# A change to a kernel

A Trainium2 kernel in raw Bass. Each change is traced through the code before it is run; then its result is given, and at the end why.

## The inputs

From the reference program:

~~~python
kernel_name = 'mk_xattn_ffn_d1_seqx_r4_2ed512'
~~~

The reference program's inputs, by name, type and shape:

~~~text
x: float32 [128, 128, 256]
ctx_1024: float32 [128, 128, 256]
L0_xattn_Wq: float32 [256, 256]
L0_xattn_Wk: float32 [256, 256]
L0_xattn_Wv: float32 [256, 256]
L0_xattn_Wo: float32 [256, 256]
L0_ffn_shared_up: float32 [2, 128, 256]
L0_ffn_shared_down: float32 [2, 256, 128]
L0_ffn_routed_up: float32 [16, 128, 256]
L0_ffn_routed_down: float32 [16, 256, 128]
L0_ffn_router_w: float32 [16, 256]
~~~

## The kernel

This version passes the check below. Parts that the changes do not touch are left out, as marked.

~~~python
import concourse.bass as bass
from concourse import mybir
from contextlib import ExitStack
F32 = mybir.dt.float32
F32R = mybir.dt.float32r
BF16 = mybir.dt.bfloat16
I32 = mybir.dt.int32
ALU = mybir.AluOpType
ACT = mybir.ActivationFunctionType
AX = mybir.AxisListType
P = 128
B, S, E = 128, 128, 256
KC = E // P
NH, HD = 16, 16
GT = 4
G = B // GT
T = GT * P
NSH, NRT, TOPK, EH = 2, 16, 4, 128
NX = NSH + NRT
HW = 2 * HD
SCALE = 1.0 / HD ** 0.5
EPS = 1e-5
CAP = B * S
ROWS = NRT * CAP
RT = 512
NT = B * S * TOPK // RT + NRT
NU = NT + G
ATT_BANKS = {"S": [0, 1, 2, 3], "K0": [4], "K1": [6], "Q0": [4], "Q1": [6], "VA": [4], "VB": [6], "PV": [5], "OTR": [7],
             "MT": [5], "OT": [7], "XT": [1, 2], "XT2": [1, 2], "RL": [1], "RX": [2], "RK": [1], "OP": [0], "ST": [4, 5, 6, 7]}
FFN_BANKS = {"TR": lambda n: [0, 1], "U": lambda n: [2 + n % 2], "DN": lambda n: [4 + 2 * (n % 2), 5 + 2 * (n % 2)]}
def attention_steps():
    out = [("LN1", 0), ("XT", 0), ("K0", 0), ("K1", 0), ("Q0", 0), ("Q1", 0), ("VA", 0), ("VB", 0), ("VA", 1), ("VB", 1),
           ("LN1", 1), ("XT", 1), ("S", 0), ("MT", 0), ("ST", 0)]
    for n in range(B):
        g, i = divmod(n, GT)
        first, second, third, after = {
            0: (("K0", g + 1), ("K1", g + 1), ("RK", g - 2), [("R2", g - 2)]),
            1: (("Q0", g + 1), ("Q1", g + 1), ("XT2", g - 1), [("LN1", g + 2)]),
            2: (("VA", 2 * g + 2), ("VB", 2 * g + 2), ("RL", g - 1), []),
            3: (("VA", 2 * g + 3), ("VB", 2 * g + 3), ("XT", g + 2), [("LN2", g), ("R1", g - 1), ("WS", g)])}[i]
        s = TOPK * (n - 2 * GT - 1)
        out += [("S", n + 1), ("SC", s), first, ("PV", n), ("SC", s + 1)]
        if i == 3:
            out.append(("RX", g - 1))
        out += [second, ("OTR", n), ("MT", n + 1), ("OT", n),
                ("SC", s + 2), third, ("OP", n), ("SC", s + 3), ("ST", n + 1)]
        out += after
    g = G
    out += [("RK", g - 2), ("R2", g - 2), ("XT2", g - 1), ("RL", g - 1), ("RX", g - 1), ("R1", g - 1), ("RK", g - 1), ("R2", g - 1)]
    out += [("SC", k) for k in range(TOPK * (B - 2 * GT - 1), TOPK * B)]
    last = {"SC": TOPK * B, "S": B, "MT": B, "ST": B, "VA": 2 * G, "VB": 2 * G}
    return [(name, n) for name, n in out if 0 <= n < last.get(name, B if name in ("PV", "OTR", "OT", "OP") else G)]
def ffn_steps():
    out, up = [("WC", 0), ("WC", 1), ("TR", 0), ("TR", 1)], 0
    for t in range(NU + 1):
        if t < NU:
            for _ in range(1 if t < NT else NSH):
                out.append(("U", up))
                up += 1
        if t + 2 < NT:
            out.append(("WC", t + 2))
        if t + 2 < NU:
            out.append(("TR", t + 2))
        if t > 0:
            out.append(("DN", t - 1))
            if t % 4 == 0 and t // 4 <= G:
                out.append(("IX", t // 4 - 1))
        if t > NT:
            out.append(("SUM", t - 1 - NT))
    return out
ATT = attention_steps()
FFN = ffn_steps()
UPS = NT + NSH * G
def ordinals():
    count, seen = [0] * 8, {}
    for steps, banks in ((ATT, lambda name, n: ATT_BANKS.get(name, [])),
                         (FFN, lambda name, n: FFN_BANKS[name](n) if name in FFN_BANKS else [])):
        for name, n in steps:
            for b in banks(name, n):
                count[b] += 1
                seen[b, name, n] = count[b]
    return seen
NTH = ordinals()
def program(nc, x, ctx_t, wq, wk, wv, wo, wall_in, rw, out):
    es = ExitStack()
    with es:
        def sem(name):
            return es.enter_context(nc.semaphore(name))
        def sb(name, shape, dt=F32):
            return es.enter_context(nc.sbuf_tensor(name, shape, dt))
        xs = nc.dram_tensor("xs", (ROWS, E), F32).ap()
        ys = nc.dram_tensor("ys", (NT * RT, E), F32).ap()
        x2d = nc.dram_tensor("x2d", (B * S, E), F32).ap()
        yd = nc.dram_tensor("yd", (B * S, E), F32).ap()
        td = nc.dram_tensor("td", (P, 4), I32).ap()
        ident = sb("ident", [P, P])
        idx = sb("idx", [P, B, TOPK], I32)
        base0 = sb("base0", [P, NRT])
        keys_of = sb("keys_of", [P, B, TOPK])
        gw = sb("gw", [P, B, TOPK])
        flat = sb("flat", [1, 4 * P], I32)
        wall = sb("wall", [P, NRT, 2, 2, E], F32R)
        wsh = sb("wsh", [P, NSH, 2, E])
        early = ExitStack()
        def sa(name, shape, dt=F32):
            return early.enter_context(nc.sbuf_tensor(name, shape, dt))
        wqs, wks, wvs, wos = (sa(k, [P, KC, E]) for k in ("wqs", "wks", "wvs", "wos"))
        wr = sa("wr", [P, KC, 2 * NRT])
        lt = sa("lt", [P, P])
# ... lines 110 to 116 left out
        cg = [sa(f"cg{k}", [P, KC, T]) for k in range(2)]
        xb = [sa(f"xb{k}", [P, GT, E]) for k in range(4)]
        xn = sa("xn", [P, GT, E])
        xt = sa("xt", [P, KC, T])
# ... lines 121 to 129 left out
        o = sa("o", [P, NH, HD])
        ot = sa("ot", [P, KC, P])
        x2 = [sa(f"xn2_{k}", [P, GT, E]) for k in range(4)]
        t32 = sa("t32", [P, KC, T])
# ... lines 134 to 137 left out
        rsum, rrec = sa("rsum", [P, GT]), sa("rrec", [P, GT])
        prob = [sa(f"prob{k}", [P, GT, NRT + TOPK]) for k in range(2)]
        top = sa("top", [P, GT, 8])
        rest = sa("rest", [P, GT, NRT + TOPK])
        gm = [sa(f"gm{k}", [P, GT + 1, NRT], BF16) for k in range(2)]
        key = sa("key", [P, GT, NRT])
        pk = sa("pk", [P, GT, 8])
        eq = sa("eq", [P, GT, TOPK, NRT])
        early.close()
        late = ExitStack()
        def sc(name, shape, dt=F32):
            return late.enter_context(nc.sbuf_tensor(name, shape, dt))
# ... lines 150 to 154 left out
        tab = sc("tab", [P, 4], I32)
        first, last, reach, skip = (sc(k, [P, NRT]) for k in ("first", "last", "reach", "skip"))
        thr, step = sc("thr", [P, 2, NRT]), sc("step", [P, 2, NRT])
        over = sc("over", [P, GT * TOPK, 2 * NRT])
        shift = sc("shift", [P, GT * TOPK])
        xr = [sc(f"xr{k}", [P, GT, E]) for k in range(3)]
        wt = [sc(f"wt{k}", [P, 2, 2, E], F32R) for k in range(3)]
# ... lines 162 to 167 left out
        yo = [sc(f"yo{k}", [P, GT, E]) for k in range(2)]
        gb = [sc(f"gb{k}", [P, GT, TOPK, E]) for k in range(2)]
        yr = [sc(f"yr{k}", [P, GT, E]) for k in range(2)]
        ob = yo
        late.close()
        banks = [es.enter_context(nc.psum_tensor(f"A{b}", [P, 512], F32)) for b in range(8)]
        w_in, ctx_in, x_in = sem("w_in"), [sem(f"ctx_in{k}") for k in range(2)], [sem(f"x_in{k}") for k in range(2)]
        const_pool, const_dve, const_set, pool_set = sem("const_pool"), sem("const_dve"), sem("const_set"), sem("pool_set")
        fill = [sem(f"fill{b}") for b in range(8)]
        drain = [sem(f"drain{b}") for b in range(8)]
        ln1_st, ln1_mv, ln1_ve, ln1_rs, xn_ready = sem("ln1_st"), sem("ln1_mv"), sem("ln1_ve"), sem("ln1_rs"), sem("xn_ready")
        m_hi, m_lo = sem("m_hi"), sem("m_lo")
# ... lines 180 to 195 left out
        def wait(eng, s, v):
            if v > 0:
                eng.wait_ge(s, v)
        def wait_filled(eng, b, stg, n):
            eng.wait_ge(fill[b], NTH[b, stg, n])
        def wait_drained(eng, b, stg, n):
            eng.wait_ge(drain[b], NTH[b, stg, n])
        def wait_free(eng, b, stg, n):
            wait(eng, drain[b], NTH[b, stg, n] - 1)
        def run(steps, parts):
            for name, n in steps:
                if name in parts:
                    parts[name](n)
        def block_rows(table_, off):
            return table_[bass.ds(off, RT), :].rearrange("(p q) e -> p q e", q=GT)
        def token_rows(table_, g):
            return table_[g * T:(g + 1) * T, :].rearrange("(i s) e -> s i e", i=GT)
        @block.sync
        def _(sp):
            def load_x(g):
                sp.dma_start(xb[g % 4][:, :, :], x[g * GT:(g + 1) * GT, :, :].rearrange("b s e -> s b e"))\
                    .then_inc(x_in[g % 2], 16)
            def load_ctx(g):
                sp.dma_start(cg[g % 2][:, :, :], ctx_t[:, g * T:(g + 1) * T].rearrange("(c p) t -> p c t", p=P))\
                    .then_inc(ctx_in[g % 2], 16)
            def LN1(g):
                if g < 2:
                    return
                wait(sp, y_kept[g % 4], 16 * (g // 4))
                load_x(g)
            def VB(n):
                g, k = divmod(n, 2)
                if k == 1 and g + 2 < G:
                    wait_filled(sp, 6, "VB", n)
                    load_ctx(g + 2)
            def LN2(g):
                sp.wait_ge(y_ready, GT * (g + 1))
                sp.dma_start(token_rows(yd, g), xb[g % 4][:, :, :]).then_inc(y_kept[g % 4], 16)
                sp.wait_ge(xn2_ready, GT * (g + 1))
                sp.dma_start(token_rows(x2d, g), x2[g % 4][:, :, :]).then_inc(x2_kept[g % 4], 16)
            def WS(g):
                if g + 2 < NRT:
                    sp.wait_ge(stage_done, g + 1)
                    load_weights(g + 2)
            def load_weights(r):
                sp.dma_start(stage[r % 2][:, :, :, :], wall_in[:, NSH + r:NSH + r + 1, :, :]).then_inc(stage_in[r % 2], 16)
            load_x(0)
            load_ctx(0)
            for dst, src in ((wks, wk), (wqs, wq), (wvs, wv), (wos, wo)):
                sp.dma_start(dst[:, :, :], src.rearrange("(c p) n -> p c n", p=P)).then_inc(w_in, 16)
            sp.dma_start(wr[:, :, 0:NRT], rw.rearrange("(c p) r -> p c r", p=P)).then_inc(w_in, 16)
# ... lines 247 to 252 left out
            for e in range(NRT):
                sp.dma_start(block_rows(xs, e * CAP), x2[3][:, :, :]).then_inc(zeroed, 16)
            run(ATT, {"LN1": LN1, "VB": VB, "LN2": LN2, "WS": WS})
            def load_y(g):
                sp.dma_start(yr[g % 2][:, :, :], token_rows(yd, g)).then_inc(yr_in[g % 2], 16)
            def load_unit(t):
                if t < NT:
                    k = 4 * (t % P) + t // P
                    off = sp.value_load(flat[0:1, k:k + 1], min_val=0, max_val=ROWS - RT)
                    sp.dma_start(xr[t % 3][:, :, :], block_rows(xs, off)).then_inc(xr_in[t % 3], 16)
                else:
                    g = t - NT
                    sp.dma_start(xr[t % 3][:, :, :], token_rows(x2d, g)).then_inc(xr_in[t % 3], 16)
                    if g < 2:
                        load_y(g)
# ... lines 268 to 274 left out
            def DN(t):
                if t < NT:
                    for k, b in enumerate(FFN_BANKS["DN"](t)):
                        wait_drained(sp, b, "DN", t)
                    sp.dma_start(block_rows(ys, t * RT), yo[t % 2][:, :, :]).then_inc(kept[t % 2], 16)
            def TR(t):
                if t + 3 < NU:
                    wait_filled(sp, 1, "TR", t)
                    load_unit(t + 3)
            def SUM(g):
                sp.wait_ge(add_done, 16 * (g + 1))
                for b in FFN_BANKS["DN"](NT + g):
                    wait_drained(sp, b, "DN", NT + g)
                sp.dma_start(token_rows(out, g), ob[g % 2][:, :, :]).then_inc(stored[g % 2], 16)
                if g + 2 < G:
                    load_y(g + 2)
# ... lines 291 to 294 left out
        def _(pe):
            mm, tr = nc.tensor.matmul, nc.tensor.transpose
            def project(b, w, c, src, cols=slice(0, T)):
                for k in range(KC):
                    ins = mm(banks[b][:, :], w[:, k, c * P:(c + 1) * P], src[:, k, cols], start=k == 0, stop=k == KC - 1)
                ins.then_inc(fill[b], 1)
            def K0(g):
                pe.wait_ge(ctx_in[g % 2], 16 * (g // 2 + 1))
                wait_free(pe, 4, "K0", g)
                project(4, wks, 0, cg[g % 2])
            def K1(g):
                wait_free(pe, 6, "K1", g)
                project(6, wks, 1, cg[g % 2])
            def Q0(g):
                wait_drained(pe, 1, "XT", g)
                wait_drained(pe, 2, "XT", g)
                wait_free(pe, 4, "Q0", g)
                project(4, wqs, 0, xt)
            def Q1(g):
                wait_free(pe, 6, "Q1", g)
                project(6, wqs, 1, xt)
            def values(n, half, b, stg):
                g, k = divmod(n, 2)
                i = 2 * k + half
                wait_free(pe, b, stg, n)
                for c in range(KC):
                    ins = mm(banks[b][:, 0:E], cg[g % 2][:, c, i * P:(i + 1) * P], wvs[:, c, :], start=c == 0, stop=c == KC - 1)
                ins.then_inc(fill[b], 1)
            def VA(n):
                values(n, 0, 4, "VA")
            def VB(n):
                values(n, 1, 6, "VB")
            def XT(g):
                wait_free(pe, 1, "XT", g)
                wait_free(pe, 2, "XT", g)
                for i in range(GT):
                    pe.wait_ge(xn_ready, g * GT + i + 1)
                    for c in range(KC):
                        ins = tr(banks[1 + c][:, i * P:(i + 1) * P], xn[:, i, c * P:(c + 1) * P], ident[:, :])
                        if i == GT - 1:
                            ins.then_inc(fill[1 + c], 1)
            def Sc(n):
                g, i = divmod(n, GT)
                if i == 0:
                    wait_drained(pe, 4, "K0", g)
                    wait_drained(pe, 6, "K1", g)
                    wait_drained(pe, 4, "Q0", g)
                    wait_drained(pe, 6, "Q1", g)
                for b in range(4):
                    wait_free(pe, b, "S", n)
                for c in range(KC):
                    for b in range(4):
                        rows = slice(32 * b, 32 * b + 32)
                        ins = mm(banks[b][:, c * 2 * P:(c + 1) * 2 * P], qt[g % 2][rows, c, i * P:(i + 1) * P],
                                 km[g % 2][rows, c, i, :, :].rearrange("p e n -> p (e n)"), start=True, stop=True)
                        if c == KC - 1:
                            ins.then_inc(fill[b], 1)
            def MT(n):
                pe.wait_ge(m_lo, n + 1)
                wait_free(pe, 5, "MT", n)
                tr(banks[5][:, 0:P], ms[n % 2][:, :, :].rearrange("p b k -> p (b k)"), ident[:, :])\
                    .then_inc(fill[5], 1)
            def ST(n):
                g, i = divmod(n, GT)
                wait_drained(pe, 5, "MT", n)
                for b in range(4):
                    wait_free(pe, 4 + b, "ST", n)
                for r in range(4):
                    c, e = divmod(r, 2)
                    for b in range(4):
                        rows = slice(32 * b, 32 * b + 32)
                        mm(banks[4 + b][:, r * P:(r + 1) * P], km[g % 2][rows, c, i, e, :], qt[g % 2][rows, c, i * P:(i + 1) * P],
                           start=True, stop=False)
                    for b in range(4):
                        rows = slice(32 * b, 32 * b + 32)
                        ins = mm(banks[4 + b][:, r * P:(r + 1) * P], sel[rows, r, :], mt[n % 2][rows, :], start=False, stop=True)
                        if r == 3:
                            ins.then_inc(fill[4 + b], 1)
            def PV(n):
                g, i = divmod(n, GT)
                stg = "VA" if i % 2 == 0 else "VB"
                wait_drained(pe, 4 if i % 2 == 0 else 6, stg, 2 * g + i // 2)
                wait_free(pe, 5, "PV", n)
                for b in range(4):
                    wait_drained(pe, 4 + b, "ST", n)
                    for q in range(4):
                        h = 4 * b + q
                        ins = mm(banks[5][32 * q:32 * q + 32, b * P:(b + 1) * P], vp[g % 2][:, i, h, :], pr[:, h, :],
                                 start=True, stop=True)
                ins.then_inc(fill[5], 1)
            def OTR(n):
                wait_drained(pe, 5, "PV", n)
                wait_free(pe, 7, "OTR", n)
                for b in range(4):
                    ins = tr(banks[7][:, b * P:(b + 1) * P], osb[:, b, :], ident[:, :])
                ins.then_inc(fill[7], 1)
            def OT(n):
                wait_drained(pe, 7, "OTR", n)
                flat = o[:, :, :].rearrange("p h d -> p (h d)")
                for c in range(KC):
                    ins = tr(banks[7][:, c * P:(c + 1) * P], flat[:, c * P:(c + 1) * P], ident[:, :])
                ins.then_inc(fill[7], 1)
            def OP(n):
                wait_drained(pe, 7, "OT", n)
                wait_free(pe, 0, "OP", n)
                for c in range(KC):
                    ins = mm(banks[0][:, 0:E], ot[:, c, :], wos[:, c, :], start=c == 0, stop=c == KC - 1)
                ins.then_inc(fill[0], 1)
            def XT2(g):
                wait_free(pe, 1, "XT2", g)
                wait_free(pe, 2, "XT2", g)
                for i in range(GT):
                    pe.wait_ge(xn2_ready, g * GT + i + 1)
                    for c in range(KC):
                        ins = tr(banks[1 + c][:, i * P:(i + 1) * P], x2[g % 4][:, i, c * P:(c + 1) * P], ident[:, :])
                        if i == GT - 1:
                            ins.then_inc(fill[1 + c], 1)
            def RL(g):
                wait_drained(pe, 1, "XT2", g)
                wait_drained(pe, 2, "XT2", g)
                wait_free(pe, 1, "RL", g)
                for c in range(KC):
                    for i in range(GT):
                        ins = mm(banks[1][32 * i:32 * i + 32, 0:P], wr[:, c, :], t32[:, c, i * P:(i + 1) * P],
                                 start=c == 0, stop=c == KC - 1)
                ins.then_inc(fill[1], 1)
            def RX(g):
                wait_drained(pe, 1, "RL", g)
                wait_free(pe, 2, "RX", g)
                tr(banks[2][:, 0:P], lt[:, :], ident[:, :]).then_inc(fill[2], 1)
            def RK(g):
                pe.wait_ge(r_mask, g + 1)
                wait_free(pe, 1, "RK", g)
                m = gm[g % 2]
                mm(banks[1][:, 0:(GT + 1) * NRT], lowb[:, :], m[:, :, :].rearrange("p i r -> p (i r)"), start=True, stop=False)
                for i in range(GT):
                    ins = mm(banks[1][:, (i + 1) * NRT:(GT + 1) * NRT], oneb[:, :],
                             m[:, i:i + 1, :].broadcast_to([P, GT - i, NRT]), start=False, stop=i == GT - 1)
                ins.then_inc(fill[1], 1)
            pe.wait_ge(const_pool, 3)
            pe.wait_ge(const_set, 1)
            pe.wait_ge(w_in, 96)
            run(ATT, {"K0": K0, "K1": K1, "Q0": Q0, "Q1": Q1, "VA": VA, "VB": VB, "XT": XT, "S": Sc, "MT": MT, "ST": ST,
                      "PV": PV, "OTR": OTR, "OT": OT, "OP": OP, "XT2": XT2, "RL": RL, "RX": RX, "RK": RK})
            def TR(t):
                pe.wait_ge(xr_in[t % 3], 16 * (t // 3 + 1))
                for c in range(KC):
                    wait_free(pe, c, "TR", t)
                for c in range(KC):
                    for q in range(GT):
                        ins = tr(banks[c][:, q * P:(q + 1) * P], xr[t % 3][:, q, c * P:(c + 1) * P], ident[:, :])
                    ins.then_inc(fill[c], 1)
            def U(r):
                t = r if r < NT else NT + (r - NT) // NSH
# ... lines 449 to 460 left out
                for k, (wgt, m) in enumerate(passes):
                    ins = mm(banks[b][:, :], wgt, m, start=k == 0, stop=k == len(passes) - 1)
                ins.then_inc(fill[b], 1)
            def DN(t):
                ups = [t] if t < NT else [NT + NSH * (t - NT) + k for k in range(NSH)]
# ... lines 466 to 473 left out
                for q in range(GT):
# ... lines 475 to 481 left out
                    for k, (h, w) in enumerate(passes):
                        ins = mm(dst, h, w, start=k == 0, stop=k == len(passes) - 1)
                    if q % 2 == 1:
                        ins.then_inc(fill[own[q // 2]], 1)
            run(FFN, {"TR": TR, "U": U, "DN": DN})
        @block.scalar
        def _(act_e):
            ac = nc.scalar.activation
            def keys(g, c, b, stg):
                wait_filled(act_e, b, stg, g)
                src = banks[b][:, :].rearrange("p (i t) -> p i t", i=GT)
                for e in range(2):
                    ins = ac(km[g % 2][:, c, :, e, :], src, ACT.Copy, scale=mask[:, e:e + 1])
                ins.then_inc(drain[b], 1)
            def K0(g):
                keys(g, 0, 4, "K0")
            def K1(g):
                keys(g, 1, 6, "K1")
            def Q0(g):
                wait_filled(act_e, 4, "Q0", g)
                ac(qt[g % 2][:, 0, :], banks[4][:, :], ACT.Copy).then_inc(drain[4], 1)
            def Q1(g):
                wait_filled(act_e, 6, "Q1", g)
                ac(qt[g % 2][:, 1, :], banks[6][:, :], ACT.Copy).then_inc(drain[6], 1)
            def XT(g):
                for c in range(KC):
                    wait_filled(act_e, 1 + c, "XT", g)
                    ac(xt[:, c, :], banks[1 + c][:, :], ACT.Copy).then_inc(drain[1 + c], 1)
            def XT2(g):
                for c in range(KC):
                    wait_filled(act_e, 1 + c, "XT2", g)
                    ac(t32[:, c, :], banks[1 + c][:, :], ACT.Copy).then_inc(drain[1 + c], 1)
            def ST(n):
                for b in range(4):
                    wait_filled(act_e, 4 + b, "ST", n)
                    ac(pr[:, 4 * b:4 * b + 4, :].rearrange("p h s -> p (h s)"), banks[4 + b][:, :], ACT.Exp, scale=SCALE)\
                        .then_inc(drain[4 + b], 1)
            def PV(n):
                wait_filled(act_e, 5, "PV", n)
                ac(osb[:, :, :].rearrange("p b s -> p (b s)"), banks[5][:, :], ACT.Copy).then_inc(drain[5], 1)
            def OT(n):
                wait_filled(act_e, 7, "OT", n)
                ac(ot[:, :, :].rearrange("p c s -> p (c s)"), banks[7][:, 0:E], ACT.Copy).then_inc(drain[7], 1)
            def RL(g):
                wait_filled(act_e, 1, "RL", g)
                ac(lt[:, :], banks[1][:, 0:P], ACT.Copy).then_inc(drain[1], 1)
            def R1(g):
                wait_drained(act_e, 2, "RX", g)
                wait(act_e, r1, 6 * g)
                ac(ex[:, :, :], ls[:, :, :], ACT.Exp).then_inc(r_exp, 1)
            act_e.wait_ge(const_set, 1)
            run(ATT, {"K0": K0, "K1": K1, "Q0": Q0, "Q1": Q1, "XT": XT, "XT2": XT2, "ST": ST, "PV": PV, "OT": OT, "RL": RL,
                      "R1": R1})
            def TR(t):
                for c in range(KC):
                    wait_filled(act_e, c, "TR", t)
                    if t < NT:
                        ac(xh[t % 2][:, c, :], banks[c][:, :], ACT.Copy).then_inc(x_hi, 1)
                    else:
                        ac(xf[t % 2][:, c, :], banks[c][:, :], ACT.Copy).then_inc(drain[c], 1)
            def U(r):
                wait_filled(act_e, 2 + r % 2, "U", r)
                if r >= 4:
                    act_e.wait_ge(h_lo, min(r - 3, NT))
                ac(act[:, r % 4, :], banks[2 + r % 2][:, :], ACT.Gelu).then_inc(drain[2 + r % 2], 1)
            def DN(t):
                if t < NT:
                    b = FFN_BANKS["DN"](t)[0]
                    wait_filled(act_e, b, "DN", t)
                    wait(act_e, kept[t % 2], 16 * (t // 2))
                    ac(yo[t % 2][:, 0:2, :].rearrange("p q e -> p (q e)"), banks[b][:, :], ACT.Copy).then_inc(drain[b], 1)
            run(FFN, {"TR": TR, "U": U, "DN": DN})
        @block.vector
        def _(dve):
            v = nc.vector
            v.memset(neg_half[:, :], -0.5)
            for k in range(2):
                v.memset(vp[k][:, :, :, :].rearrange("p i h w -> p (i h w)"), 0.0).then_inc(const_dve, 1)
                v.memset(ms[k][:, :, :].rearrange("p b k -> p (b k)"), 0.0)
                v.memset(gm[k][:, :, :], 0.0)
                for j in range(TOPK):
                    v.memset(prob[k][:, :, NRT + j:NRT + j + 1], -1.0 - j)
            v.memset(oneb[:, :], 1.0)
# ... lines 565 to 575 left out
            v.tensor_copy(lowb[:, :], lower[:, :])
            v.tensor_copy(sel[:, :, :], sel32[:, :, :]).then_inc(const_set, 1)
            def LN1(g):
                dve.wait_ge(x_in[g % 2], 16 * (g // 2 + 1))
                for i in range(GT):
                    ins = v.bn_stats(st1[:, i, :], xb[g % 4][:, i, :])
                ins.then_inc(ln1_st, 1)
                dve.wait_ge(ln1_st, g + 1)
                wait(dve, xn_ready, GT * g)
                for i in range(GT):
                    ins = v.bn_aggr(mv1[:, i, :], st1[:, i, :])
                ins.then_inc(ln1_mv, 1)
            def values(n, half, b, stg):
                g, k = divmod(n, 2)
                wait_filled(dve, b, stg, n)
                v.tensor_copy(vp[g % 2][:, 2 * k + half, :, 0:HD], banks[b][:, 0:E].rearrange("p (h d) -> p h d", h=NH))\
                    .then_inc(drain[b], 1)
            def VA(n):
                values(n, 0, 4, "VA")
            def VB(n):
                values(n, 1, 6, "VB")
            def Sc(n):
                for b in range(4):
                    wait_filled(dve, b, "S", n)
                    v.reduce_max(ms[n % 2][:, b, 0:4], banks[b][:, :].rearrange("p (h t) -> p h t", h=4), AX.X)\
                        .then_inc(drain[b], 1)
                for b in range(4):
                    wait_drained(dve, b, "S", n)
                m4 = ms[n % 2][:, :, 0:4]
                bf = mb[:, :].rearrange("p (b r) -> p b r", b=4)
                v.tensor_copy(bf, m4).then_inc(m_hi, 1)
                dve.wait_ge(m_hi, n + 1)
                v.tensor_tensor(ms[n % 2][:, :, 4:8], m4, bf, ALU.subtract).then_inc(m_lo, 1)
            def OTR(n):
                wait_filled(dve, 7, "OTR", n)
                src = banks[7][:, :].rearrange("p (h w) -> p h w", h=NH)
                v.reciprocal(rd[:, :], src[:, :, HD]).then_inc(rd_ready, 1)
                dve.wait_ge(rd_ready, n + 1)
                v.tensor_tensor(o[:, :, :], src[:, :, 0:HD], rd[:, :].unsqueeze(2).broadcast_to([P, NH, HD]), ALU.mult)\
                    .then_inc(drain[7], 1)
            def MT(n):
                wait_filled(dve, 5, "MT", n)
                v.tensor_copy(mt[n % 2][:, :], banks[5][:, 0:P]).then_inc(drain[5], 1)
            def OP(n):
                g, i = divmod(n, GT)
                wait_filled(dve, 0, "OP", n)
                v.tensor_tensor(xb[g % 4][:, i, :], banks[0][:, 0:E], xb[g % 4][:, i, :], ALU.add).then_inc(drain[0], 1)
                wait_drained(dve, 0, "OP", n)
                v.bn_stats(st2[:, i, :], xb[g % 4][:, i, :]).then_inc(y_ready, 1)
            def LN2(g):
                dve.wait_ge(y_ready, GT * (g + 1))
                wait(dve, xn2_ready, GT * g)
                for i in range(GT):
                    ins = v.bn_aggr(mv2[:, i, :], st2[:, i, :])
                ins.then_inc(ln2_mv, 1)
            def RX(g):
                lg = banks[2][:, 0:P].rearrange("p (i r) -> p i r", i=GT)[:, :, 0:NRT]
                wait_filled(dve, 2, "RX", g)
                v.reduce_max(lmax[:, :], lg, AX.X).then_inc(r_max, 1)
                dve.wait_ge(r_max, g + 1)
                v.tensor_tensor(ls[:, :, :], lg, lmax[:, :].unsqueeze(2).broadcast_to([P, GT, NRT]), ALU.subtract)\
                    .then_inc(drain[2], 1)
            def R1(g):
                done = [6 * g]
                def link(ins):
                    done[0] += 1
                    ins.then_inc(r1, 1)
                    dve.wait_ge(r1, done[0])
                pb = prob[g % 2]
                dve.wait_ge(r_exp, g + 1)
                link(v.reduce_sum(rsum[:, :], ex[:, :, :], AX.X))
                link(v.reciprocal(rrec[:, :], rsum[:, :]))
                link(v.tensor_tensor(pb[:, :, 0:NRT], ex[:, :, :], rrec[:, :].unsqueeze(2).broadcast_to([P, GT, NRT]), ALU.mult))
                for i in range(GT):
                    ins = v.max(top[:, i, :], pb[:, i, 0:NRT])
                link(ins)
                link(v.tensor_copy(top[:, :, TOPK:8], pb[:, :, NRT:NRT + TOPK]))
                for i in range(GT):
                    ins = v.match_replace(rest[:, i, :], top[:, i, :], pb[:, i, :], -9.0)
                link(ins)
                v.tensor_scalar(gm[g % 2][:, 0:GT, :], rest[:, :, 0:NRT], 0.0, None, ALU.is_lt).then_inc(r_mask, 1)
            def R2(g):
                done = [6 * g]
                def link(ins):
                    done[0] += 1
                    ins.then_inc(r2, 1)
                    dve.wait_ge(r2, done[0])
                wait_filled(dve, 1, "RK", g)
                rk = banks[1][:, 0:(GT + 1) * NRT].rearrange("p (i r) -> p i r", i=GT + 1)
                link(v.tensor_tensor(key[:, :, :], rk[:, 0:GT, :], base[:, :].unsqueeze(1).broadcast_to([P, GT, NRT]), ALU.add))
                v.tensor_tensor(base[:, :], rk[:, GT, :], base[:, :], ALU.add).then_inc(drain[1], 1)
                link(v.tensor_tensor(key[:, :, :], key[:, :, :], gm[g % 2][:, 0:GT, :], ALU.mult))
                for i in range(GT):
                    ins = v.max(pk[:, i, :], key[:, i, :])
                link(ins)
                v.tensor_scalar(idx[:, g * GT:(g + 1) * GT, :], pk[:, :, 0:TOPK], -1.0, None, ALU.add).then_inc(rows_set, 1)
                v.tensor_copy(keys_of[:, g * GT:(g + 1) * GT, :], pk[:, :, 0:TOPK])
                for i in range(GT):
                    ins = v.tensor_tensor(eq[:, i, :, :], key[:, i:i + 1, :].broadcast_to([P, TOPK, NRT]),
                                          pk[:, i, 0:TOPK].unsqueeze(2).broadcast_to([P, TOPK, NRT]), ALU.is_equal)
                link(ins)
                for i in range(GT):
                    ins = v.tensor_tensor(eq[:, i, :, :], eq[:, i, :, :],
                                          prob[g % 2][:, i:i + 1, 0:NRT].broadcast_to([P, TOPK, NRT]), ALU.mult)
                link(ins)
                link(v.reduce_sum(gw[:, g * GT:(g + 1) * GT, :], eq[:, :, :, :], AX.X))
                wait_drained(dve, 1, "RK", g)
            def WS(g):
                if g < NRT:
                    s = stage[g % 2][:, :, :, :]
                    dve.wait_ge(stage_in[g % 2], 16 * (g // 2 + 1))
                    hi, lo = wall[:, g:g + 1, :, 0, :], wall[:, g:g + 1, :, 1, :]
                    v.tensor_copy(hi, s).then_inc(stage_hi, 1)
                    dve.wait_ge(stage_hi, g + 1)
                    v.tensor_tensor(lo, s, hi.bitcast(F32), ALU.subtract).then_inc(stage_done, 1)
            run(ATT, {"LN1": LN1, "VA": VA, "VB": VB, "S": Sc, "OTR": OTR, "MT": MT, "OP": OP, "LN2": LN2, "RX": RX, "R1": R1,
                      "R2": R2, "WS": WS})
            done = [0]
            def link(ins):
                done[0] += 1
                ins.then_inc(table, 1)
                dve.wait_ge(table, done[0])
            for k in range(4):
                dve.wait_ge(sent[k], 16 * TOPK * B // 4)
                dve.wait_ge(y_kept[k], 16 * (G // 4))
                dve.wait_ge(x2_kept[k], 16 * (G // 4))
            v.memset(cum[0][:, 0:8], 0.0)
            v.memset(cum[1][:, 0:8], 0.0)
            v.memset(dend[:, NRT - 1:NRT], 0.0)
            v.tensor_scalar(low_end[:, :], base0[:, :], -1.0, None, ALU.add)
            link(v.tensor_tensor(cnt[:, :], base[:, :], base0[:, :], ALU.subtract))
            link(v.tensor_scalar(ci[:, :], cnt[:, :], float(RT - 1), None, ALU.add))
            link(v.tensor_scalar(nbi[:, :], ci[:, :], 9, None, ALU.arith_shift_right))
            v.tensor_scalar(hi_end[:, :], base[:, :], -float(RT + 1), None, ALU.add)
            link(v.tensor_copy(cum[0][:, 8:8 + NRT], nbi[:, :]))
            v.tensor_tensor(end[:, :], hi_end[:, :], low_end[:, :], ALU.max)
            v.tensor_scalar(jump[:, :], cum[0][:, 8:8 + NRT], -float(RT), float(CAP), ALU.mult, ALU.add)
            for k, d in enumerate((1, 2, 4, 8)):
                a, b = cum[k % 2], cum[(k + 1) % 2]
                if k == 0:
                    link(v.tensor_tensor(b[:, 8:8 + NRT], a[:, 8:8 + NRT], a[:, 8 - d:8 - d + NRT], ALU.add))
                    v.tensor_tensor(dend[:, 0:NRT - 1], end[:, 1:NRT], end[:, 0:NRT - 1], ALU.subtract)
                else:
                    link(v.tensor_tensor(b[:, 8:8 + NRT], a[:, 8:8 + NRT], a[:, 8 - d:8 - d + NRT], ALU.add))
            wide = [P, 2, NRT]
            def per_expert(a):
                return a.unsqueeze(1).broadcast_to(wide)
            dve.wait_ge(table_iota, 1)
            link(v.tensor_scalar(blk[:, :], row[:, :], cum[0][:, 7 + NRT:8 + NRT], None, ALU.min))
            v.tensor_scalar(row[:, :], blk[:, :], float(RT), -float(RT), ALU.mult, ALU.add)
            link(v.tensor_tensor(past[:, :, :], blk[:, :].unsqueeze(2).broadcast_to(wide), per_expert(cum[0][:, 8:8 + NRT]),
                                 ALU.is_gt))
# ... lines 728 to 732 left out
            link(v.reduce_sum(l_of[:, :], hop_end[:, :, :], AX.X))
            v.tensor_tensor(o_of[:, :], row[:, :], o_of[:, :], ALU.add)
            link(v.tensor_scalar(l_of[:, :], l_of[:, :], end[:, 0:1], None, ALU.add))
            v.tensor_tensor(tab[:, 0:2], o_of[:, :], l_of[:, :], ALU.min).then_inc(table_set, 1)
            v.tensor_copy(thr[:, 0, :], low_end[:, :])
            v.tensor_copy(thr[:, 1, :], end[:, :])
            v.tensor_scalar(skip[:, :], cum[0][:, 7:7 + NRT], float(RT), None, ALU.mult)
            link(v.tensor_tensor(reach[:, :], jump[:, :], end[:, :], ALU.add))
            v.tensor_tensor(first[:, :], skip[:, :], base0[:, :], ALU.subtract)
            link(v.tensor_tensor(reach[:, :], low_end[:, :], reach[:, :], ALU.subtract))
            link(v.tensor_scalar(step[:, 1, :], reach[:, :], float(CAP - RT), None, ALU.add))
            v.tensor_copy(step[:, 0, 0:1], first[:, 0:1])
            link(v.tensor_tensor(last[:, :], first[:, :], step[:, 1, :], ALU.add))
            link(v.tensor_tensor(step[:, 0, 1:NRT], first[:, 1:NRT], last[:, 0:NRT - 1], ALU.subtract))
            def IX(g):
                cols = keys_of[:, g * GT:(g + 1) * GT, :].rearrange("p i k -> p (i k)")
                wide = [P, GT * TOPK, 2 * NRT]
                def all_keys(a):
                    return a[:, :, :].rearrange("p s e -> p (s e)").unsqueeze(1).broadcast_to(wide)
                link(v.tensor_tensor(over[:, :, :], cols.unsqueeze(2).broadcast_to(wide), all_keys(thr), ALU.is_gt))
                link(v.tensor_tensor(over[:, :, :], over[:, :, :], all_keys(step), ALU.mult))
                link(v.reduce_sum(shift[:, :], over[:, :, :], AX.X))
                v.tensor_tensor(idx[:, g * GT:(g + 1) * GT, :].rearrange("p i k -> p (i k)"), cols, shift[:, :], ALU.add)\
                    .then_inc(idx_set, 1)
            def TR(t):
                for c in range(KC if t < NT else 0):
                    dve.wait_ge(x_hi, KC * t + c + 1)
                    v.tensor_tensor(xl[t % 2][:, c, :], banks[c][:, :], xh[t % 2][:, c, :].bitcast(F32), ALU.subtract)\
                        .then_inc(drain[c], 1)
            def U(r):
                if r < NT:
                    wait_drained(dve, 2 + r % 2, "U", r)
                    v.tensor_copy(hh[:, r % 4, :], act[:, r % 4, :]).then_inc(h_hi, 1)
            def DN(t):
                if t < NT:
                    b = FFN_BANKS["DN"](t)[1]
                    wait_filled(dve, b, "DN", t)
                    wait(dve, kept[t % 2], 16 * (t // 2))
                    v.tensor_copy(yo[t % 2][:, 2:4, :].rearrange("p q e -> p (q e)"), banks[b][:, :]).then_inc(drain[b], 1)
            def SUM(g):
                p = g % 2
# ... lines 774 to 776 left out
                def part(i):
                    return banks[own[i // 2]][:, (i % 2) * E:(i % 2 + 1) * E]
                for k, b in enumerate(own):
                    wait_filled(dve, b, "DN", NT + g)
                    v.tensor_tensor(banks[b][:, :], banks[b][:, :], yr[p][:, 2 * k:2 * k + 2, :].rearrange("p q e -> p (q e)"),
                                    ALU.add).then_inc(add_done, 1)
                for k in range(TOPK):
                    dve.wait_ge(got[p], 16 * GT * TOPK * (g // 2 + 1))
                    for i in range(GT):
                        before = i // 2 if k == 0 else 2 + (k - 1) * GT + i
                        dve.wait_ge(add_done, 16 * g + before + 1)
                        out_ = part(i) if k < TOPK - 1 else ob[p][:, i, :]
                        ins = v.scalar_tensor_tensor(out_, gb[p][:, i, k, :], gw[:, g * GT + i, k:k + 1], part(i),
                                                     ALU.mult, ALU.add)
                        if k == TOPK - 1 and i % 2 == 1:
                            ins.then_inc(drain[own[i // 2]], 1)
                        else:
                            ins.then_inc(add_done, 1)
            run(FFN, {"TR": TR, "U": U, "DN": DN, "IX": IX, "SUM": SUM})
        @block.gpsimd
        def _(pool):
# ... lines 798 to 803 left out
            pool.wait_ge(pool_set, 4)
            q.affine_select(out=ident[:, :], in_=ident[:, :], compare_op=ALU.not_equal, fill=1.0,
                            base=0, pattern=[[-1, P]], channel_multiplier=1).then_inc(const_pool, 1)
            q.affine_select(out=lower[:, :], in_=lower[:, :], compare_op=ALU.is_gt, fill=0.0,
                            base=0, pattern=[[1, P]], channel_multiplier=-1).then_inc(const_pool, 1)
            for k in range(8):
# ... lines 810 to 814 left out
            q.memset(x2[3][:, :, :], 0.0).then_inc(zeros_set, 1)
            def LN1(g):
                pool.wait_ge(ln1_mv, g + 1)
                q.tensor_scalar(ve1[:, :], mv1[:, :, 1], EPS, None, ALU.add).then_inc(ln1_ve, 1)
                pool.wait_ge(ln1_ve, g + 1)
                q.tensor_tensor(rs1[:, :], ve1[:, :], neg_half[:, :], ALU.pow).then_inc(ln1_rs, 1)
                pool.wait_ge(ln1_rs, g + 1)
                if g > 0:
                    wait_filled(pool, 1, "XT", g - 1)
                    wait_filled(pool, 2, "XT", g - 1)
                for i in range(GT):
                    q.tensor_scalar(xn[:, i, :], xb[g % 4][:, i, :], mv1[:, i, 0:1], rs1[:, i:i + 1],
                                    ALU.subtract, ALU.mult).then_inc(xn_ready, 1)
            def LN2(g):
                pool.wait_ge(ln2_mv, g + 1)
                q.tensor_scalar(ve2[:, :], mv2[:, :, 1], EPS, None, ALU.add).then_inc(ln2_ve, 1)
                pool.wait_ge(ln2_ve, g + 1)
                q.tensor_tensor(rs2[:, :], ve2[:, :], neg_half[:, :], ALU.pow).then_inc(ln2_rs, 1)
                pool.wait_ge(ln2_rs, g + 1)
                wait(pool, sent[g % 4], 16 * TOPK * GT * (g // 4))
                wait(pool, x2_kept[g % 4], 16 * (g // 4))
                if g == 3:
                    pool.wait_ge(zeroed, 16 * NRT)
                for i in range(GT):
                    q.tensor_scalar(x2[g % 4][:, i, :], xb[g % 4][:, i, :], mv2[:, i, 0:1], rs2[:, i:i + 1],
                                    ALU.subtract, ALU.mult).then_inc(xn2_ready, 1)
            def SC(s):
                n, k = divmod(s, TOPK)
                g, i = divmod(n, GT)
                if s == 0:
                    pool.wait_ge(zeroed, 16 * NRT)
                pool.wait_ge(rows_set, g + 1)
                pool.wait_ge(xn2_ready, GT * (g + 1))
                q.indirect_dma_start(xs, bass.IndirectOffsetOnAxis(ap=idx[:, n, k:k + 1], axis=0),
                                     x2[g % 4][:, i, :], None).then_inc(sent[g % 4], 16)
            pool.wait_ge(const_dve, 3)
            run(ATT, {"LN1": LN1, "LN2": LN2, "SC": SC})
# ... lines 852 to 855 left out
            def WC(t):
                if t >= 3:
                    wait_filled(pool, FFN_BANKS["DN"](t - 3)[1], "DN", t - 3)
                k = 4 * (t % P) + 2 + t // P
                e = pool.value_load(flat[0:1, k:k + 1], min_val=0, max_val=NRT - 1)
                q.tensor_copy(wt[t % 3][:, :, :, :].rearrange("p a b e -> p (a b e)"),
                              wall[:, bass.ds(e, 1), :, :, :].rearrange("p n a b e -> p (n a b e)")).then_inc(wc, 1)
            def U(r):
                if r < NT:
                    pool.wait_ge(h_hi, r + 1)
                    q.tensor_tensor(hl[:, r % 4, :], act[:, r % 4, :], hh[:, r % 4, :].bitcast(F32), ALU.subtract)\
                        .then_inc(h_lo, 1)
                if r >= NT and (r - NT) % NSH == 0:
                    gather((r - NT) // NSH)
# ... lines 870 to 887 left out
    def c(a):
        return np.ascontiguousarray(a)
    def heads(w):
        w = np.asarray(w).reshape(4, 2, 2, HD, E).transpose(1, 0, 2, 3, 4)
        return c(w.reshape(E, E).T)
# ... lines 893 to 904 left out
def kernel(**inputs):
# ... lines 906 to 912 left out
    args = [nc.dram_tensor(f"in_{k}", a.shape, mybir.dt.from_np(a.dtype), kind="ExternalInput").ap()
            for k, a in arrays.items()]
    out = nc.dram_tensor("out", (B, S, E), F32, kind="ExternalOutput").ap()
# ... lines 916 to 919 left out
~~~

## The check

Each version is built for the chip and then run in the instruction-level simulator with its race detector on. The run must end, and the outputs must be finite and agree with the reference within bounds. A version can fail by a data race, a semaphore race, a deadlock, NaN or inf, wrong values, a read of memory that it has not written, or a refusal by the build. The simulator fills memory that was never written with NaN and refuses most reads of bytes that still belong to an earlier tile.

## Change 1, to the kernel above

~~~diff
--- before.py
+++ after.py
@@ -26,28 +26,37 @@
 NT = B * S * TOPK // RT + NRT
 NU = NT + G
 ATT_BANKS = {"S": [0, 1, 2, 3], "K0": [4], "K1": [6], "Q0": [4], "Q1": [6], "VA": [4], "VB": [6], "PV": [5], "OTR": [7],
-             "MT": [5], "OT": [7], "XT": [1, 2], "XT2": [1, 2], "RL": [1], "RX": [2], "RK": [1], "OP": [0], "ST": [4, 5, 6, 7]}
+             "MT": [5], "OT": [7], "XT": [1, 2], "XT2": [1, 2], "RL": [1], "RX": [2], "RK": [1], "OP": [7], "ST": [4, 5, 6, 7]}
 FFN_BANKS = {"TR": lambda n: [0, 1], "U": lambda n: [2 + n % 2], "DN": lambda n: [4 + 2 * (n % 2), 5 + 2 * (n % 2)]}
 def attention_steps():
     out = [("LN1", 0), ("XT", 0), ("K0", 0), ("K1", 0), ("Q0", 0), ("Q1", 0), ("VA", 0), ("VB", 0), ("VA", 1), ("VB", 1),
            ("LN1", 1), ("XT", 1), ("S", 0), ("MT", 0), ("ST", 0)]
     for n in range(B):
         g, i = divmod(n, GT)
-        first, second, third, after = {
-            0: (("K0", g + 1), ("K1", g + 1), ("RK", g - 2), [("R2", g - 2)]),
-            1: (("Q0", g + 1), ("Q1", g + 1), ("XT2", g - 1), [("LN1", g + 2)]),
-            2: (("VA", 2 * g + 2), ("VB", 2 * g + 2), ("RL", g - 1), []),
-            3: (("VA", 2 * g + 3), ("VB", 2 * g + 3), ("XT", g + 2), [("LN2", g), ("R1", g - 1), ("WS", g)])}[i]
-        s = TOPK * (n - 2 * GT - 1)
-        out += [("S", n + 1), ("SC", s), first, ("PV", n), ("SC", s + 1)]
+        behind, first, second, third = {
+            0: (("R1", g - 2), ("K0", g + 1), ("K1", g + 1), None),
+            1: (None, ("Q0", g + 1), ("Q1", g + 1), ("XT2", g - 1)),
+            2: (("LN1", g + 2), ("VA", 2 * g + 2), ("VB", 2 * g + 2), ("RL", g - 1)),
+            3: (("WS", g), ("VA", 2 * g + 3), ("VB", 2 * g + 3), ("XT", g + 2))}[i]
+        s = TOPK * (n - 2 * GT - 2)
+        out += [("S", n + 1)]
+        if behind:
+            out.append(behind)
+        out += [("SC", s), first]
+        if i == 1:
+            out += [("RK", g - 2), ("R2", g - 2)]
+        out += [("PV", n), ("SC", s + 1)]
         if i == 3:
             out.append(("RX", g - 1))
-        out += [second, ("OTR", n), ("MT", n + 1), ("OT", n),
-                ("SC", s + 2), third, ("OP", n), ("SC", s + 3), ("ST", n + 1)]
-        out += after
+        out += [second, ("OTR", n), ("MT", n + 1), ("SC", s + 2)]
+        if third:
+            out.append(third)
+        out += [("OT", n), ("ST", n + 1), ("OP", n), ("SC", s + 3)]
+        if i == 3:
+            out.append(("LN2", g))
     g = G
-    out += [("RK", g - 2), ("R2", g - 2), ("XT2", g - 1), ("RL", g - 1), ("RX", g - 1), ("R1", g - 1), ("RK", g - 1), ("R2", g - 1)]
-    out += [("SC", k) for k in range(TOPK * (B - 2 * GT - 1), TOPK * B)]
+    out += [("R1", g - 2), ("RK", g - 2), ("R2", g - 2), ("XT2", g - 1), ("RL", g - 1), ("RX", g - 1), ("R1", g - 1), ("RK", g - 1), ("R2", g - 1)]
+    out += [("SC", k) for k in range(TOPK * (B - 2 * GT - 2), TOPK * B)]
     last = {"SC": TOPK * B, "S": B, "MT": B, "ST": B, "VA": 2 * G, "VB": 2 * G}
     return [(name, n) for name, n in out if 0 <= n < last.get(name, B if name in ("PV", "OTR", "OT", "OP") else G)]
 def ffn_steps():
@@ -396,10 +405,10 @@
                 ins.then_inc(fill[7], 1)
             def OP(n):
                 wait_drained(pe, 7, "OT", n)
-                wait_free(pe, 0, "OP", n)
-                for c in range(KC):
-                    ins = mm(banks[0][:, 0:E], ot[:, c, :], wos[:, c, :], start=c == 0, stop=c == KC - 1)
-                ins.then_inc(fill[0], 1)
+                wait_free(pe, 7, "OP", n)
+                for c in range(KC):
+                    ins = mm(banks[7][:, E:2 * E], ot[:, c, :], wos[:, c, :], start=c == 0, stop=c == KC - 1)
+                ins.then_inc(fill[7], 1)
             def XT2(g):
                 wait_free(pe, 1, "XT2", g)
                 wait_free(pe, 2, "XT2", g)
@@ -618,9 +627,9 @@
                 v.tensor_copy(mt[n % 2][:, :], banks[5][:, 0:P]).then_inc(drain[5], 1)
             def OP(n):
                 g, i = divmod(n, GT)
-                wait_filled(dve, 0, "OP", n)
-                v.tensor_tensor(xb[g % 4][:, i, :], banks[0][:, 0:E], xb[g % 4][:, i, :], ALU.add).then_inc(drain[0], 1)
-                wait_drained(dve, 0, "OP", n)
+                wait_filled(dve, 7, "OP", n)
+                v.tensor_tensor(xb[g % 4][:, i, :], banks[7][:, E:2 * E], xb[g % 4][:, i, :], ALU.add).then_inc(drain[7], 1)
+                wait_drained(dve, 7, "OP", n)
                 v.bn_stats(st2[:, i, :], xb[g % 4][:, i, :]).then_inc(y_ready, 1)
             def LN2(g):
                 dve.wait_ge(y_ready, GT * (g + 1))
~~~

### Trace

1. The hunks, in order.
 - `ATT_BANKS`: "OP" moves from bank 0 to bank 7. This alters every ordinal in `NTH` for banks 0 and 7.
 - `attention_steps`: R1(g-2) moves to i=0, after S. LN1(g+2) moves to i=2 and WS(g) to i=3, both right after S. RK/R2(g-2) move to i=1 before PV. `third` moves ahead of OT, and ST(n+1) ahead of OP(n). The SC lag grows from 9 tokens to 10, and the tail gains R1(G-2). Touched: ex, ls, prob, gm, key, idx, stage, xb, xn, x2, pr and all banks.
 - PE `OP`: matmul into `banks[7][:, E:2 * E]`, with fill[7].
 - DVE `OP`: reads the same columns, with drain[7].

2. Bank 7 by hand. The prologue has ST(0), ordinal 1. Trip n=0 gives OTR(0)=2, OT(0)=3, ST(1)=4, OP(0)=5. Trip n=1 gives 6, 7, 8, 9. In general OTR(n)=4n+2 and OP(n)=4n+5. At n=127 ST(128) is filtered, so OTR=510, OT=511, OP=512.
 PE at n=0: OTR waits drain[7]>=1 and OT waits 2. ST(1) has `wait_free(pe, 4 + b, "ST", n)`, so 3. OP waits `wait_drained(pe, 7, "OT", n)`=3 and `wait_free(pe, 7, "OP", n)`=4. OTR(1) waits 5. Each user starts only after the previous reader has drained, so TensorE never writes bank 7 beside a reader. Drains alternate DVE (OTR), ACT (OT), ACT (ST), DVE (OP). Each needs its own fill, and that fill needs the previous drain, so no count can be met by a different increment.

3. Does OP damage data in bank 7? Its start=True matmul clears written-bits over the whole 2 KiB bank, as the Trainium skill's PSUM page states. ST(n+1) is the earlier accumulation there. It closed with `stop=True` and ACT drained it before OP began, so nothing open is lost. Columns 256..511 fit one bank. DVE reads bank 7 as its only PSUM input and xb from SBUF, which is legal.

4. Can PE and ACT lock over ST before OP? ACT's order is OT(n), ST(n+1). PE's order is OT(n), ST(n+1), OP(n). ACT OT needs PE OT. PE ST needs ACT OT (bank 7), DVE MT(n+1) (bank 5), and the `first` and `second` drains (banks 4 and 6). DVE runs S, first and second (only where they are VA and VB, at i=2 and i=3), OTR, MT and then OP, so it reaches MT before it blocks on OP's fill. PE OP needs ACT ST(n+1), whose only waits are PE fills already issued. No cycle.

5. Single-buffered SBUF around OP and ST. Is `ot` overwritten early? ACT OT(n+1) waits fill OT(n+1), which PE issues after OP(n), and matmuls complete in program order. `o`: DVE OTR(n+1) waits a fill issued after PE's OT(n). `osb`: ACT PV(n+1) waits a fill behind OTR(n). `pr`: ACT ST(n+1) writes after ST(n+1)'s fill, behind PV(n) on PE; PV(n+1) waits all four ST(n+1) drains. All closed by fills.

6. Bank 0 without OP. S(n+1) now waits only for S(n)'s drain there, done by `reduce_max`. FFN TR(0) then waits for S(127), through recomputed ordinals. DN on bank 7 follows OP(127), ordinal 512. DN's own waits are partly left out, but that helper's table includes the new entry.

7. Router chain, group r. XT2(r) is at group r+1, i=1; RL(r) at i=2; RX(r) at i=3; R1(r) at group r+2, i=0; RK and R2(r) at i=1. Trip with r=0: RX(0) at n=7, R1(0) at n=8, RK/R2(0) at n=9.
 ACT R1(0) waits `wait_drained(act_e, 2, "RX", g)`, from DVE's n=7. DVE R1 waits r_exp, and ACT reaches R1 after ST(8), which earlier DVE work feeds. PE RK waits r_mask from DVE at n=8, and free bank 1, last used by S(10), which DVE drains before R2. DVE R2 then waits RK's fill. On PE, S(10) and Q0(3) stand in front of RK. Q0(3) needs XT(3) drained by ACT, and bank 4 free of ST(9), also ACT's work. No wait on later DVE work, so no cycle.

8. Is `ls` or `ex` clobbered with R1 delayed? RX(1) at n=11 writes ls. DVE R1(0) at n=8 had waited r_exp, so ACT's read is complete. `ex`: ACT R1(1) waits r1>=6. R1's links number reduce_sum, reciprocal, multiply, max, copy, match_replace: six, matching `6 * g`. `prob` and `gm`: R1(r+2) writes slot r%2 in group r+4, after R2(r), which waited RK(r)'s fill and so PE's read of gm. R2's scalar `done = [6 * g]` also meets six links.

9. Bank 1 at i=1: S(n+1), RK, XT2. XT2 waits RK's drain, which sits on the `base` update after the linked key read. At i=2: S, RL. At i=3: S, XT. Bank 2 at i=3: S, RX, XT, where RX waits RL's drain for `lt`. `t32` is rewritten by ACT XT2(r+1) only after its fill, long behind RL(r) on PE. Ordinals follow this order automatically.

10. Scatter lag. Trip n reaches token n-10. At i=2 that is token 0 of group g-2, whose rows come from R2(g-2) at i=1 of group g, earlier in the list; `pool.wait_ge(rows_set, g + 1)` holds the data order. First: n=10, s=0. Last in the loop: n=127, s=468..471. The tail begins 4*(128-10)=472, with no gap or repeat.
 Is x2 overwritten before a scatter reads it? LN2(g) waits sent[g%4] for group g-4. By the end of group g, Pool has issued through token 1 of group g-2, so all of group g-4 is issued and no later scatter of that slot is in flight. No hang and no shared count.

11. LN1(g+2) at i=2. SP waits y_kept for group g-2's store, which SP LN2(g-2) issued after `y_ready`. SP's LN2 also waits xn2_ready for group g-2, so Pool's reading of xb is complete. Pool overwrites xn only after both XT(g+1) fills, from i=3 of group g-1. XT(g+2) comes at i=3, after this LN1. DVE's `wait(dve, xn_ready, GT * g)` refers to a previous group's Pool work. Fine.

12. WS(g) at i=3 before VB. DVE waits stage_in, loaded by WS(g-2) or the prologue (partly left out, unchanged). SP then waits stage_done g+1 from that same DVE step. DVE depends on nothing SP issues afterwards, since SP's later load_ctx(g+2) serves group g+2.

13. km, qt and vp are still two-deep. K0(g+1) at trip 4g replaces group g-1's keys, whose last reader ST(4g-1) sits in trip 4g-2, ahead of K0's matmul on PE. VA(2g+2) at i=2 replaces vp of group g-1, whose last PV was trip 4g-1.

14. Tail. Loop end leaves RX(30) done and R1(29)/R2(29) done. The tail runs R1(30), RK(30), R2(30), XT2(31), RL(31), RX(31), R1(31), RK(31), R2(31). Thus RX(31) follows R1(30) over ls, and each group appears once. The DVE table phase still follows OP(127) and R2(31), and waits all sent, y_kept and x2_kept.

15. Weighing. No fault found. The riskiest new access is OP's write to bank 7 after ST(n+1), closed by `wait_free(pe, 7, "OP", n)` with OTR(n+1)'s matching wait. A left-out line naming bank 0 for OP remains possible, but nothing printed suggests one. The forecast is a pass.

Verdict before the run: it passes the check (chance of passing: 91 in 100).

### Result

The version passed the check.

## Why change 1 passed

A near version deadlocked:

~~~text
DeadlockException: Deadlock detected!
simulate(): machine quiescent with 23 timeline(s) still parked — deadlock:
  core 0 I-104: parked on SemWait { wait: SyncWait { sync_type: semaphore, id: 160, ant_name: Some("stage_done"), wait_mode: sem_ge_imm, wait_value: Some(3), wait_reg: None }, receive_overhead_ns: 0 }
  core 0 I-23288: parked on SemWait { wait: SyncWait { sync_type: semaphore, id: 113, ant_name: Some("fill4"), wait_mode: sem_ge_imm, wait_value: Some(24), wait_reg: None }, receive_overhead_ns: 8 }
[cut]
~~~

From that version to this one:

~~~diff
--- before.py
+++ after.py
@@ -35,13 +35,22 @@
         g, i = divmod(n, GT)
         behind, first, second, third = {
-            0: (("R1", g - 2), ("K0", g + 1), ("K1", g + 1), ("RK", g - 2)),
-            1: (("R2", g - 2), ("Q0", g + 1), ("Q1", g + 1), ("XT2", g - 1)),
+            0: (("R1", g - 2), ("K0", g + 1), ("K1", g + 1), None),
+            1: (None, ("Q0", g + 1), ("Q1", g + 1), ("XT2", g - 1)),
             2: (("LN1", g + 2), ("VA", 2 * g + 2), ("VB", 2 * g + 2), ("RL", g - 1)),
             3: (("WS", g), ("VA", 2 * g + 3), ("VB", 2 * g + 3), ("XT", g + 2))}[i]
         s = TOPK * (n - 2 * GT - 2)
-        out += [("S", n + 1), behind, ("SC", s), first, ("PV", n), ("SC", s + 1)]
+        out += [("S", n + 1)]
+        if behind:
+            out.append(behind)
+        out += [("SC", s), first]
+        if i == 1:
+            out += [("RK", g - 2), ("R2", g - 2)]
+        out += [("PV", n), ("SC", s + 1)]
         if i == 3:
             out.append(("RX", g - 1))
-        out += [second, ("OTR", n), ("MT", n + 1), third, ("SC", s + 2), ("OT", n), ("ST", n + 1), ("OP", n), ("SC", s + 3)]
+        out += [second, ("OTR", n), ("MT", n + 1), ("SC", s + 2)]
+        if third:
+            out.append(third)
+        out += [("OT", n), ("ST", n + 1), ("OP", n), ("SC", s + 3)]
         if i == 3:
             out.append(("LN2", g))
~~~

The easiest place to break was bank 1, which S, RK, XT2, RL and XT share. RK(r) frees it only through R2(r) on DVE, and PE's `Sc` waits for all four banks before its first matmul. R2(r) must therefore precede, in DVE's order, the next S after RK(r). `out += [("RK", g - 2), ("R2", g - 2)]` ensures this: S(10), Q0(3), RK(0), R2(0), and only then S(11).

The near version put RK(0) as `third` in trip 8 and R2(0) as `behind` in trip 9, after S(10). PE at S(10) waits for drain[1] of RK(0). DVE at S(10) waits for a fill that PE has not issued, with R2(0) queued behind it. That is a cycle.

The message fits. Bank 4 numbers `first` of trip n as 6+2n, so fill4 >= 24 is likely ACT waiting for Q0(3) in trip 9, which PE cannot reach. stage_done >= 3 is SP in WS(2), trip 11. The printed part shows neither the PE nor the DVE wait. The rule comes from the code: engines run their lists in order, with counted waits. The original kernel was protected by `[("R2", g - 2)]` in `after`, ahead of the next S.

On a chip. No chip run of this version is shown, and a pass in the simulator leaves that open.

The trace in hindsight. The forecast was right. Step 7 decided it: S(10) is drained before R2(0), and RK(0) has "No wait on later DVE work", so R2(0) can drain bank 1 before S(11). Step 15 names bank 7 as riskiest; the near version's run shows that the RK and R2 order in bank 1 was the tighter place. Two small slips did no harm. Step 1 says that every ordinal of banks 0 and 7 changes, but S(0) and S(1) keep 1 and 2 in bank 0, and ST(0), OTR(0), OT(0) and ST(1) keep 1 to 4 in bank 7. In step 12 the load after VB(2g+3), counted from the loop's g, serves group g+3, since VB's own g is one higher; DVE still does not wait on it there. Recounted: OP(127) is 512 in bank 7, the scatter tail starts at 472, and R1 and R2 have six links each. The pass settles, for the simulator, the doubts resting on left-out lines: DN's waits in step 6, the prologue loads in step 12, and a stray bank 0 name for OP in step 15.

To carry over. When per-engine step lists are reordered around a shared PSUM bank, check that the step draining each fill comes, on its own engine, before any step that needs the bank's next fill. Here that means R2 after RK, with no S between them.
